# A change to a kernel

A Trainium2 kernel in raw Bass. Each change is traced through the code before it is run; then its result is given, and at the end why.

## The inputs

From the reference program:

~~~python
kernel_name = 'mk_hybrid_d2_jaxref_r8_120c12'
~~~

The reference program's inputs, by name, type and shape:

~~~text
L0_attn_a_x: float32 [16, 256, 128]
L0_attn_a_conv1_w: float32 [512, 1, 5]
L0_attn_a_conv1_b: float32 [512]
L0_attn_a_conv2_w: float32 [128, 4, 5]
L0_attn_a_conv2_b: float32 [128]
L0_attn_a_ln0_g: float32 [128]
L0_attn_a_ln0_b: float32 [128]
L0_attn_a_Wq: float32 [4, 128, 128]
L0_attn_a_bq: float32 [4, 128]
L0_attn_a_Wk: float32 [4, 128, 128]
L0_attn_a_bk: float32 [4, 128]
L0_attn_a_Wv: float32 [4, 128, 128]
L0_attn_a_bv: float32 [4, 128]
L0_attn_a_lnA_g: float32 [4, 128]
L0_attn_a_lnA_b: float32 [4, 128]
L0_attn_a_W1: float32 [128, 512]
L0_attn_a_b1: float32 [512]
L0_attn_a_W2: float32 [512, 128]
L0_attn_a_b2: float32 [128]
L0_attn_a_ln2_g: float32 [128]
L0_attn_a_ln2_b: float32 [128]
L0_attn_b_w_qkv: float32 [384, 128]
L0_attn_b_w_proj: float32 [128, 128]
L0_ffn_router_w: float32 [8, 128]
L0_ffn_router_b: float32 [8]
L0_ffn_expert_w: float32 [8, 128, 128]
L0_ffn_expert_b: float32 [8, 128]
L1_attn_a_Wqkv: float32 [128, 384]
L1_attn_a_bqkv: float32 [384]
L1_attn_a_Wo: float32 [128, 128]
L1_attn_a_bo: float32 [128]
L1_attn_b_Wqkv: float32 [384, 128]
L1_attn_b_bqkv: float32 [384]
L1_attn_b_Wo: float32 [128, 128]
L1_attn_b_bo: float32 [128]
L1_attn_b_wq: float32 [8]
L1_attn_b_wk: float32 [8]
L1_ffn_gamma: float32 [128]
L1_ffn_beta: float32 [128]
L1_ffn_Wr: float32 [128, 8]
L1_ffn_br: float32 [8]
L1_ffn_W1: float32 [8, 128, 512]
L1_ffn_b1: float32 [8, 512]
L1_ffn_W2: float32 [8, 512, 128]
L1_ffn_b2: float32 [8, 128]
~~~

## The kernel

This version passes the check below. Parts that the changes do not touch are left out, as marked.

~~~python
from collections import namedtuple
from contextlib import ExitStack
import numpy as np
import concourse.bass as bass
from concourse import mybir
F32 = mybir.dt.float32
BF16 = mybir.dt.bfloat16
U32 = mybir.dt.uint32
I32 = mybir.dt.int32
ALU = mybir.AluOpType
ACT = mybir.ActivationFunctionType
AX = mybir.AxisListType
P = 128
B = 16
N = 256
NT = N // P
C = 128
NH = 16
HD = C // NH
RW = 32
# ... lines 21 to 33 left out
SLOTS = 2 * P
MOST = HALF * P // SLOTS
TILES = 2 * MOST + E - 1
GY = 6
ROWS = TILES * SLOTS
FETCHED = 3
GR = 4
GROUPS = HALF // GR
def semaphores(nc, ctx, prefix, names):
    sems = {n: nc.alloc_semaphore(f"{prefix}_{n}") for n in names.split()}
# ... lines 44 to 59 left out
def spread(ap, n):
    return ap.unsqueeze(len(ap.shape)).broadcast_to([*ap.shape, n])
def column(t, l):
    return t[:, :].rearrange("p (l o) -> p l o", o=1)[:, l, :]
def conv_phase(nc, g):
# ... lines 65 to 73 left out
    QG = P // RW
    SETS = NG // QG
    RING = 3
    with ExitStack() as ctx:
# ... lines 78 to 87 left out
        w2 = sb("w2", [P, NG, 3, RW])
        wr = sb("wr", [P, NG, RW])
# ... lines 90 to 104 left out
        HT, ident, PS = g["HT"], g["ident"], g["PS"]
# ... lines 106 to 121 left out
        def _(sp):
# ... lines 123 to 147 left out
        def _(pool):
# ... lines 149 to 186 left out
        def _(v):
            def expand():
                v.wait_ge(s["w"], first)
                n = NG * NT * MULT
                v.tensor_tensor(w1[0:KR - 1, :, :].rearrange("p g (k c) -> p (g k) c", c=GC), spread(v1[0:KR - 1, :], GC),
                                m1[0:KR - 1, :].unsqueeze(1).broadcast_to([KR - 1, n, GC]), ALU.mult).then_inc(s["w1"], 1)
                n = NG * 3 * NT
                v.tensor_tensor(w2[:, :, :, :].rearrange("p g d (k c) -> p (g d k) c", c=GC), spread(v2[:, :], GC),
                                m2[:, :].unsqueeze(1).broadcast_to([P, n, GC]), ALU.mult).then_inc(s["w2"], 1)
# ... lines 196 to 260 left out
        def _(pe):
# ... lines 262 to 280 left out
            def conv2(i, k):
# ... lines 282 to 286 left out
                for q in range(QG):
                    pe.matmul(bank_y[RW * q:RW * (q + 1), k * n:(k + 1) * n], lhsT=wr[0:KR, QG * k + q, :],
                              rhs=windows(i, QG * k + q), start=True, stop=False, skip_group_check=True)
                for d in range(3):
                    for q in range(QG):
                        last = pe.matmul(bank_y[RW * q:RW * (q + 1), k * n:(k + 1) * n], lhsT=w2[:, QG * k + q, d, :],
# ... lines 293 to 325 left out
        def _(act):
# ... lines 327 to 358 left out
def linear_phase(nc, g):
    U = 4
    K = B * L
    with ExitStack() as ctx:
        s = semaphores(nc, ctx, "la", "zero pkv pq kv q k qs ks kcs ksum kmean km kvm kvbd kv2 kv2s den dens z qc qsn out yz y "
                                      "stats mv ve nm rstd shift un unt h blank late rows")
# ... lines 365 to 392 left out
        HT, ident, PS = g["HT"], g["ident"], g["PS"]
# ... lines 394 to 398 left out
        def rows(i, stored):
            return HT[:, i // (U * L) * U + i % U, :] if stored else h[:, i % U, :]
        def source(i):
            return rows(i, layer(i) == 0)
        def target(i):
            return rows(i, layer(i) == L - 1)
        @block.sync
        def _(sp):
# ... lines 407 to 411 left out
            for u in range(PARTS):
                rows = g["xs"][u].rearrange("(k p f) c -> k p (f c)", p=P, f=SLOTS // P)
                for k in range(TILES):
                    sp.dma_start(rows[k], blank[:, :]).then_inc(s["rows"], 16)
            for k in range(TILES):
                some = slice(k * SLOTS, (k + 1) * SLOTS)
                sp.dma_start(g["xs_back"][some, :], g["blank_rows"][some, :]).then_inc(s["rows"], 16)
            sp.wait_ge(s["late"], 16 * (len(g["late_loads"]) + 1))
            sp.wait_ge(s["rows"], 16 * (PARTS + 1) * TILES)
        @block.gpsimd
        def _(pool):
# ... lines 423 to 449 left out
        def _(v):
# ... lines 451 to 462 left out
            def take_kv(i):
                u = i % U
                bias = g["bkv"][:, layer(i), :].unsqueeze(1).broadcast_to([P, NT, 2 * C])
# ... lines 466 to 516 left out
        def _(pe):
# ... lines 518 to 555 left out
            def values(i):
# ... lines 557 to 560 left out
                for t in range(NT):
                    part, tok = A[u][:, t * C:(t + 1) * C], slice(t * P, (t + 1) * P)
# ... lines 563 to 587 left out
        def _(act):
# ... lines 589 to 645 left out
def ffn_phase(nc, g):
    U = 2
    steps = B // U
    with ExitStack() as ctx:
# ... lines 650 to 662 left out
        X, HT, ident, PS = g["X"], g["HT"], g["ident"], g["PS"]
# ... lines 664 to 668 left out
        gain = g["ln2_g"][:, :].unsqueeze(1).broadcast_to([P, U * NT, C])
        shift = g["ln2_b"][:, :].unsqueeze(1).broadcast_to([P, U * NT, C])
# ... lines 671 to 680 left out
        def _(pool):
# ... lines 682 to 698 left out
        def _(v):
# ... lines 700 to 727 left out
        def _(pe):
# ... lines 729 to 756 left out
        def _(act):
            act.preload_act_table_set("gelu_and_others")
            act.activation(g["identb"][:, :], ident[:, :], ACT.Copy)
            act.activation(g["trib"][:, :], g["tri"][:, 0, 0:P], ACT.Copy)
# ... lines 761 to 779 left out
def moe0_phase(nc, g, name):
# ... lines 781 to 786 left out
    with ExitStack() as ctx:
# ... lines 788 to 809 left out
        X, ident, PS = g["X"], g["ident"], g["PS"]
# ... lines 811 to 814 left out
        first = g["first"][:, :].unsqueeze(1).broadcast_to([P, U * NT, E])
# ... lines 816 to 823 left out
        def _(pool):
# ... lines 825 to 858 left out
        def _(v):
# ... lines 860 to 869 left out
            def prepare(i, par, add_last_bias=lambda: None, beside=lambda k: None):
# ... lines 871 to 886 left out
                bias = g["rb0"][:, :].unsqueeze(1).broadcast_to([P, NT, E])
# ... lines 888 to 954 left out
        def _(pe):
# ... lines 956 to 984 left out
                for u in range(U):
                    if b == 0:
                        finished(pe, s["acc"], ((i * NT + h) * EB - 1) * U + u)
                    else:
                        finished(pe, s["side"], ((i * NT + h - 1) * U + u + 1) * EB - 1)
                    pe.matmul(Y[u][:, b, :], lhsT=rT[:, par, u, h * P:(h + 1) * P],
                              rhs=g["ew0"][:, EB * b:EB * (b + 1), :], start=True, stop=True).then_inc(s["all"], 1)
            def prepare(i, par):
                turn_r(i, par)
                prepare_logits(i, par)
                products(i, par, 0, 0)
                turn_hot(i, par)
                products(i, par, 0, 1)
            def step(i, par, ahead):
                prepare_bias(i)
                if ahead:
                    turn_r(i + 1, 1 - par)
                products(i, par, 1, 0)
                if ahead:
                    prepare_logits(i + 1, 1 - par)
                products(i, par, 1, 1)
                if ahead:
                    products(i + 1, 1 - par, 0, 0)
                    turn_hot(i + 1, 1 - par)
                    products(i + 1, 1 - par, 0, 1)
            rounds(prepare, step)
        @block.scalar
        def _(act):
            def prepare_r(i):
                finished(act, s["rt"], i - 1)
                act.wait_ge(s["shift"], i + 1)
                for u in range(U):
                    for h in range(NT):
                        last = act.activation(r[:, u, h, :], xv[:, i, u, h, :], ACT.Identity, bias=shift[:, u, h:h + 1],
                                              scale=rstd[:, u, h:h + 1])
                last.then_inc(s["r"], 1)
            def prepare_rT(i, par):
                act.wait_ge(s["rt"], i + 1)
                for u in range(U):
                    last = act.activation(rT[:, par, u, :], T[u][:, 0:N], ACT.Copy)
                last.then_inc(s["rT"], 1)
            def prepare_exp(i):
                act.wait_ge(s["d"], i + 1)
                act.activation(dd[:, :, :, :], dd[:, :, :, :], ACT.Exp).then_inc(s["ex"], 1)
            def prepare_wsT(i):
                act.wait_ge(s["wst"], i + 1)
                finished(act, s["bias"], i - 1)
                for u in range(U):
                    last = act.activation(wsT[:, u, :], T[u][0:E, 0:N], ACT.Copy)
                last.then_inc(s["wsT"], 1)
            def prepare(i, par):
                prepare_r(i)
                prepare_rT(i, par)
                prepare_r(i + 1)
                prepare_exp(i)
                prepare_wsT(i)
            def weigh(i, par, h):
                for u in range(U):
                    act.wait_ge(s["all"], ((i * NT + h) * 2 + 1) * U + u + 1)
                    for e in range(EB):
                        act.activation(side[:, par, e, u, h, :], Y[u][:, 1, e * C:(e + 1) * C], ACT.Copy,
                                       scale=hot[:, par, u, h, EB + e:EB + e + 1]).then_inc(s["side"], 1)
            def step(i, par, ahead):
                act.wait_ge(s["ws"], i + 1)
                finished(act, s["added"], i - 2)
                weigh(i, par, 0)
                if ahead:
                    prepare_rT(i + 1, 1 - par)
                    prepare_exp(i + 1)
                weigh(i, par, 1)
                if ahead:
                    prepare_wsT(i + 1)
                if i + 2 < steps:
                    prepare_r(i + 2)
            rounds(prepare, step)
Routing = namedtuple("Routing", "s s1 s2 pos te tef clear consts stats aggr root residual scaled turn_rows take_rows "
                                "logits biased choose exps count ranks place scatter")
def attention_phase(nc, g, name, scale=1.0, norm_eps=None, weights=False, bias=False, causal=False, keep_max=False,
                    deflate=False, route=None, tail=False, table=False):
    G = 4
# ... lines 1065 to 1071 stand in the diff
    if keep_max:
        AHEAD0, AHEAD1, AHEAD2 = 4, 3, 2
        NSB, EXPS = 3, 1
        if causal:
            AT = {"rt": 0, "rT": 1, "minus1": 0, "turn1": 2, "take1": 4, "oT1": 3, "qkv": 4, "raw": 4,
                  "ot": 6, "y": 7, "minus0": 11, "turns": 8, "kT": 9, "qT": 9, "yt": 10, "yT": 10,
                  "oT0": 13, "proj": 12, "turn0": 13, "take0": 14, "x": 12, "stats": 5, "aggr": 9,
                  "rstd": 11, "r": 12, "newton": 0, "unit": 1, "wn": 2, "hi": 3, "lo": 3, "sq": 7,
                  "ss": 9, "affine": 10, "root": 13}
        else:
            AT = {"rt": 0, "rT": 0, "minus1": 0, "turn1": 2, "take1": 2, "oT1": 3, "qkv": 4, "raw": 5,
                  "ot": 6, "y": 6, "minus0": 11, "turns": 9, "kT": 8, "qT": 8, "yt": 10, "yT": 10,
                  "oT0": 13, "proj": 12, "turn0": 13, "take0": 13, "x": 13, "stats": 10, "aggr": 10,
                  "rstd": 9, "r": 9, "newton": 0, "unit": 1, "wn": 1, "hi": 2, "lo": 1, "sq": 5,
                  "ss": 7, "affine": 8, "root": 14}
    else:
        AHEAD0, AHEAD1, AHEAD2 = 3, 2, 1
        NSB, EXPS = 4, 2
        AT = {"vsq": 0, "stats": 2, "aggr": 3, "rstd": 5, "vv": 2, "r": 9, "oT1": 1, "ot": 5, "y": 4,
              "rt": 8, "rT": 8, "yv": 5, "qkv": 9, "raw": 5, "dot": 10, "yd": 10, "sq": 10,
              "turns": 13, "qT": 14, "kT": 14, "oT0": 12, "yt": 14, "yT": 14, "ss": 13, "affine": 12,
              "proj": 15, "x": 15, "root": 0, "newton": 3, "unit": 5, "hi": 5, "lo": 6}
    GROUP_AT = 3
    EARLY = 4 if keep_max else 0
    UNIT_AT = {2 * i + 3: i for i in range(GROUPS)}
    LAST_UNIT = 2 * GROUPS + 1
    CHOICE_AT = {(LAST_UNIT + 1, 3): 0, (LAST_UNIT + 1, 6): 1, (LAST_UNIT + 1, 9): 2, (LAST_UNIT + 1, 12): 3}
    TAIL_AT = {((0, 1, 2, 4, 6, 8)[i // 3], 3 + 5 * (i % 3)): i for i in range(HALF)}
    n_prob = NT * N - (P if causal else 0)
    SEG = 3 if causal else NT
    seg_len = P if causal else N
    with ExitStack() as ctx:
        s = semaphores(nc, ctx, name, "zero consts stats mv vareps rstd r rt rT qkv0 qkv1 raw0 raw sq ss sse ln root nwa "
                                      "nwb nwc rn unit wn hi lo kt qt kT qT top mx seg nhi0 nhi1 nlo0 nlo1 turn0 turn1 qh0 "
                                      "qh1 sc exp tri pv oT0 oT1 ot den y vsq vv vmax vinv yv dot dotv vd yd yt yT proj xb x"
                                      + " tg0 tg1 tg2 tg3 tg4 tg5 tcm1 tcm" * tail
                                      + " rb0 rb1 cps cs tps vconst vtab" * table)
        def sb(nm, shape, dt=F32):
            return ctx.enter_context(nc.sbuf_tensor(name + nm, shape, dt))
        half = sb("half", [P, NT])
        eps = sb("eps", [P, NT])
        st = sb("st", [P, NT, 6])
        mv = sb("mv", [P, NT, 2])
        ve = sb("ve", [P, NT])
        rstd = sb("rstd", [P, NT])
        r = sb("r", [P, NT, C])
        rT = sb("rT", [P, N])
        wqk = sb("wqk", [P, C])
        qk = sb("qk", [P, NT, 2 * C])
        sq = sb("sq", [P, NT, 2 * C])
        ss = sb("ss", [P, NT, 2 * NH])
        rn = sb("rn", [P, NT, 2 * NH])
        ln = sb("ln", [P, NT, 2 * NH])
        nw = sb("nw", [P, NT, 2 * NH])
        qT = sb("qT", [P, 2, G, N], BF16)
        qM = sb("qM", [P, G, N], BF16)
        kT = sb("kT", [P, 4, G, N], BF16)
        mx = sb("mx", [P, NH, SEG])
        prob = sb("prob", [P, RING, NT * N])
        oT = sb("oT", [P, G, N])
        den = sb("den", [P, NT, NH])
        y = sb("y", [P, NT, C])
        vs = sb("vs", [P, NT, C])
        t = sb("t", [P, NT, C])
        dot = sb("dot", [P, NT, NH])
        vv = sb("vv", [P, NT, NH])
        yT = sb("yT", [P, N])
        X, ident, PS = g["X"], g["ident"], g["PS"]
        parts, va, identb, trib = g["parts"], g["va"], g["identb"], g["trib"]
        wqkv, wo = g[name + "_wqkv"], g[name + "_wo"]
        SB = [PS[:, i, :] for i in range(NSB)]
        if keep_max:
            MB = PS[:, 3:5, :]
            MB0 = [PS[:, 0:2, :] if j % 2 and j < PAIRS - 1 else MB for j in range(PAIRS)]
            OB, M0, M1 = PS[:, 5, :], PS[:, 6, :], PS[:, 7, :]
            bank_qkv, bank_k, bank_q = (M1, M0), M1, M0
        else:
            OB, M0, M1, M2 = PS[:, 4, :], PS[:, 5, :], PS[:, 6, :], PS[:, 7, :]
            bank_qkv, bank_k, bank_q = (M2, M2), M2, M1
        if table:
# ... lines 1152 to 1158 left out
        def lane(h):
            return RW * (h % S)
# ... lines 1161 to 1163 left out
        if table:
            @block.sync
            def _(sp):
                sp.dma_start(g["wtab"][:, :, 0:FF + FJ], g["wtab_in"]).then_inc(s["vtab"], 16)
                sp.wait_ge(s["vconst"], 1)
                sp.dma_start(g["wtab"][:, :, FF + FJ:WROW], vconst[:, :].unsqueeze(1).broadcast_to([E, P, C]))\
                  .then_inc(s["vtab"], 16)
                sp.wait_ge(s["vtab"], 32)
        if route:
            @block.sync
            def _(sp):
# ... lines 1175 to 1180 left out
                rows = g["xs"][0].rearrange("(i h p) c -> p i h c", h=SLOTS // P, p=P)
                for i in range(FETCHED):
                    sp.dma_start(g["gx"][:, i], rows[:, i]).then_inc(route.s[f"gx{i}"], 16)
        @block.gpsimd
        def _(pool):
# ... lines 1186 to 1196 left out
            def prepare_r(b):
# ... lines 1198 to 1203 left out
                if bias:
                    pool.wait_ge(s["r"], b + 1)
                    pool.tensor_tensor(X[:, b], X[:, b], g[name + "_bo"][:, :].unsqueeze(1).broadcast_to([P, NT, C]),
# ... lines 1207 to 1227 left out
            def prepare_wn(b):
                pool.wait_ge(s["consts"], 1)
                pool.wait_ge(s["unit"], b + 1)
                pool.tensor_tensor(qk[:, :, C:2 * C], qk[:, :, C:2 * C], wqk[:, :].unsqueeze(1).broadcast_to([P, NT, C]),
# ... lines 1232 to 1238 left out
            def select(b, j):
                pool.wait_ge(s["exp"], b * NH + 2 * j + 2)
                for h in (2 * j, 2 * j + 1):
                    part = prob[:, h % RING, :].rearrange("p (t n) -> p t n", n=N)[:, :, 0:P]
                    last = pool.affine_select(out=part, in_=part, compare_op=ALU.is_ge, fill=0.0, base=0,
# ... lines 1244 to 1268 left out
            def step(b):
                for h in range(NH):
                    if causal and h % 2:
# ... lines 1272 to 1292 left out
                    if b + AHEAD0 < B:
                        if h == AT["rstd"]:
                            prepare_rstd(b + AHEAD0)
                        if h == AT["r"] and keep_max:
# ... lines 1297 to 1305 left out
            if keep_max:
# ... lines 1307 to 1309 left out
            for b in range(AHEAD1):
                if b + 1 < AHEAD0 and not keep_max:
                    prepare_rstd(b + 1)
                if b == 2 and keep_max:
# ... lines 1314 to 1318 left out
                if b == 1 and keep_max:
# ... lines 1320 to 1339 left out
        def _(v):
# ... lines 1341 to 1384 left out
            def prepare_hi(b):
                v.wait_ge(s["wn" if weights else "unit" if normed else "raw"], b + 1)
                finished(v, s["kt"], b - 2)
                finished(v, s["turn1" if keep_max else "qt"], b - 2)
                for w in range(2):
                    rows = parts[:, b % 2, :, w, :, 0:KEYED].rearrange("p t n (k d) -> p t n k d", d=HD)
                    for t in range(NT):
                        src = qk[:, t, w * C:(w + 1) * C].rearrange("p (n d) -> p n d", d=HD)
                        last = v.tensor_copy(rows[:, t, :, 0:2 + w:1 + w], src.unsqueeze(2).broadcast_to([P, NH, 2, HD]))
                last.then_inc(s["hi"], 1)
            def take_q(b):
                if keep_max:
# ... lines 1397 to 1401 left out
            def prepare_max(b, j):
                v.wait_ge(s["top"], b * PAIRS + j + 1)
                bank = MB if b else MB0[j]
                v.tensor_reduce(mx[:, 2 * j:2 * j + 2, :],
                                bank[:, :, 0:SEG * seg_len].rearrange("p h (s n) -> p h s n", n=seg_len), AX.X,
                                ALU.max).then_inc(s["mx"], 1)
            def prepare_minus(b, half):
                part = slice(half * HN, (half + 1) * HN)
                finished(v, s[("turn0", "turn1")[half]], b - 2)
                v.wait_ge(s["mx"], b * PAIRS + (half + 1) * PAIRS // 2)
                if causal:
# ... lines 1413 to 1415 left out
                hi, lo = (parts[:, b % 2, :, 0, part, KEYED + k] for k in range(2))
# ... lines 1417 to 1420 left out
            def complete_y(b):
                finished(v, s["yt"], b - 1)
                v.wait_ge(s["ot"], b + 1)
                cols = [(M0, M1)[h][:, :].rearrange("p (n r) -> p n r", r=RW) for h in range(NT)]
# ... lines 1425 to 1446 left out
            def complete_x(b):
# ... lines 1448 to 1450 left out
                v.tensor_tensor(X[:, b], X[:, b], M1[:, 0:N].rearrange("p (t c) -> p t c", t=NT),
                                ALU.add).then_inc(s["x"], 1)
            def step(b):
                for h in range(NH):
                    if keep_max and h % 2 == 0 and b + 1 < B:
                        prepare_max(b + 1, h // 2)
                    if keep_max and h == AT["minus1"]:
                        prepare_minus(b, 1)
                    if keep_max and h == AT["minus0"] and b + 1 < B:
# ... lines 1460 to 1479 left out
                    if b + AHEAD0 < B:
# ... lines 1481 to 1484 left out
                        if h == AT["r"] and not keep_max:
# ... lines 1486 to 1498 left out
            def route_step(b, h):
# ... lines 1500 to 1505 left out
                if b - 1 in UNIT_AT and h == 2:
                    route.biased(v, UNIT_AT[b - 1], M1)
                if (b, h) in CHOICE_AT:
                    route.choose(v, 0, CHOICE_AT[b, h])
                if b == LAST_UNIT + 1:
                    if h == 13:
                        route.count(v, 0)
                    if h == 15:
                        route.place(v, 0, 0, M1)
                if b == LAST_UNIT + 2 and h == 8:
                    route.place(v, 0, 1, M1)
# ... lines 1517 to 1529 left out
            for b in range(2):
                prepare_stats(b)
                prepare_aggr(b)
                if not keep_max:
# ... lines 1534 to 1536 left out
            for b in range(2):
                prepare_raw(b)
                if keep_max and b == 1:
# ... lines 1540 to 1542 left out
                if b < AHEAD2 and not (keep_max and b):
                    prepare_hi(b)
                if b + 2 < AHEAD0 and not (keep_max and b):
                    prepare_stats(b + 2)
                    prepare_aggr(b + 2)
                if b == 1 and not keep_max:
                    prepare_r(2)
                if b == 0 and not keep_max:
                    take_q(0)
                    if table:
                        constant_rows()
            if keep_max:
                for j in range(PAIRS):
                    prepare_max(0, j)
                    if j == PAIRS // 2 - 1:
                        prepare_minus(0, 0)
                    if j == PAIRS - 3:
                        prepare_hi(1)
                        prepare_stats(3)
                        prepare_aggr(3)
                    if j == PAIRS - 2:
                        prepare_raw(2)
                take_q(1)
                if normed:
                    prepare_ss(2)
            steps(step)
            complete_y(B - 1)
            if deflate:
                complete_vv(B - 1)
                complete_dot(B - 1)
            complete_x(B - 1)
        @block.tensor
        def _(pe):
            def turned(dst, b, what, groups):
                for i, gg in enumerate(groups):
                    for h in range(NT):
                        last = turn(nc, dst.bitcast(BF16)[:, i * N + h * P:i * N + (h + 1) * P],
                                    parts[:, b % 2, h, what, S * gg:S * gg + S, :], identb[:, :])
                return last
            def prepare_rt(b):
                pe.wait_ge(s["r"], b + 1)
                for h in range(NT):
                    last = turn(nc, M0[:, h * P:(h + 1) * P], r[:, h, :], ident[:, :])
                last.then_inc(s["rt"], 1)
            def prepare_qkv(b, h):
                pe.wait_ge(s["rT"], b + 1)
                pe.matmul(bank_qkv[h][:, 0:3 * C], lhsT=rT[:, h * P:(h + 1) * P], rhs=wqkv[:, :],
                          start=True, stop=True).then_inc(s["qkv1" if h else "qkv0"], 1)
            def turn_k(b):
                pe.wait_ge(s["lo"], b + 1)
                turned(bank_k, b, 1, range(G)).then_inc(s["kt"], 1)
            def turn_q(b):
                pe.wait_ge(s["lo"], b + 1)
                turned(bank_q, b, 0, range(G)).then_inc(s["qt"], 1)
            def turn_minus(b, half):
                pe.wait_ge(s[("nlo0", "nlo1")[half]], b + 1)
                turned(M0, b, 0, range(half * G // 2, (half + 1) * G // 2)).then_inc(s[("turn0", "turn1")[half]], 1)
            def prepare_top(b, j):
                if j == 0:
                    pe.wait_ge(s["kT"], b + 1)
                    pe.wait_ge(s["qT"], b + 1)
                finished(pe, s["mx"], b * PAIRS + j - 1 if b or j == PAIRS - 1 else j - 2)
                bank = MB if b else MB0[j]
                for t in range(NT):
                    keys = (t + 1) * P if causal else N
                    for i in range(2):
                        h = 2 * j + i
                        rows = slice(lane(h), lane(h) + KEYED)
                        last = pe.matmul(bank[:, i, t * seg_len:t * seg_len + keys],
                                         lhsT=qT[rows, b % 2, h // S, t * P:(t + 1) * P],
                                         rhs=kT[rows, b % 4, h // S, 0:keys], start=(t == 0 or not causal),
                                         stop=not causal, skip_group_check=causal)
                if causal:
                    for i in range(2):
                        for at in (0, 2):
                            last = pe.matmul(bank[:, i, at * P:(at + 1) * P], lhsT=identb[:, :], rhs=trib[:, :],
                                             start=False, stop=True, skip_group_check=True)
                last.then_inc(s["top"], 1)
            def scores(b, j):
                if j == 0:
                    pe.wait_ge(s["kT"], b + 1)
                    pe.wait_ge(s["qh0" if keep_max else "qT"], b + 1)
                if j == PAIRS // 2 and keep_max:
                    pe.wait_ge(s["qh1"], b + 1)
                finished(pe, s["exp"], b * NH + 2 * j + 1 - NSB)
                for t in range(NT):
# ... lines 1629 to 1640 stand in the diff
                        pe.wait_ge(s["vconst"], 1)
                    finished(pe, s["oT1"], b - 1)
                    pe.wait_ge(s["raw"], b + 1)
                if gg == G // 2:
                    pe.wait_ge(s["oT0"], b + 1)
                if causal:
                    pe.wait_ge(s["tri"], b * PAIRS + 2 * gg + 2)
                else:
                    pe.wait_ge(s["exp"], b * NH + S * gg + S)
                for t in range(NT):
                    lo = t * P if causal else 0
                    at = N if t else 0
                    for j in range(S):
                        h = S * gg + j
                        last = pe.matmul(OB[RW * j:RW * (j + 1), gg % 2 * N + lo:gg % 2 * N + N], lhsT=va[:, b % 4, t, h, :],
                                         rhs=prob[:, h % RING, at:at + N - lo], start=(t == 0), stop=(t == NT - 1),
                                         skip_group_check=causal)
                last.then_inc(s["pv"], S)
            def complete_ot(b):
                pe.wait_ge(s["oT1"], b + 1)
                for h in range(NT):
                    for gg in range(G):
                        last = turn(nc, (M0, M1)[h][:, gg * P:(gg + 1) * P], oT[:, gg, h * P:(h + 1) * P], ident[:, :])
                last.then_inc(s["ot"], 1)
            def complete_yt(b):
                pe.wait_ge(s["yd" if deflate else "y"], b + 1)
                for h in range(NT):
                    last = turn(nc, M0[:, h * P:(h + 1) * P], y[:, h, :], ident[:, :])
                last.then_inc(s["yt"], 1)
            def complete_proj(b):
                pe.wait_ge(s["yT"], b + 1)
                for h in range(NT):
                    last = pe.matmul(M1[:, h * C:(h + 1) * C], lhsT=yT[:, h * P:(h + 1) * P], rhs=wo[:, :],
                                     start=True, stop=True)
                last.then_inc(s["proj"], 1)
            def group(b, h):
                if h % S == GROUP_AT:
                    if h > S:
                        products(b, h // S - 1)
                    elif b:
                        products(b - 1, G - 1)
            def step_with_max(b):
                for h in range(NH):
# ... lines 1684 to 1689 stand in the diff
                    if h == AT["rt"] and b + AHEAD1 < B:
                        prepare_rt(b + AHEAD1)
                    if h == AT["turn1"]:
                        if b + AHEAD1 < B:
                            pe.wait_ge(s["rT"], b + AHEAD1 + 1)
                        turn_minus(b, 1)
                    if h == AT["qkv"] and b + AHEAD1 < B:
                        if route and b - 1 in UNIT_AT:
                            pe.wait_ge(route.s["lgb"], UNIT_AT[b - 1] + 1)
                        if route and b == LAST_UNIT + 2:
                            pe.wait_ge(route.s["rb"], 1)
                        if b >= 2:
                            pe.wait_ge(s["x"], b - 1)
                        else:
                            pe.wait_ge(s["kT"], b + 2)
                        prepare_qkv(b + AHEAD1, 0)
                        pe.wait_ge(s["qh1"], b + 1)
                        prepare_qkv(b + AHEAD1, 1)
                    if h == AT["ot"] and b:
                        if b + AHEAD1 < B:
                            pe.wait_ge(s["raw"], b + AHEAD1 + 1)
                        else:
                            pe.wait_ge(s["qh1"], b + 1)
                            pe.wait_ge(s["x"], b - 1)
                        complete_ot(b - 1)
                    if h == AT["turns"] and b + AHEAD2 < B:
                        if b:
                            pe.wait_ge(s["y"], b)
                        else:
                            pe.wait_ge(s["raw"], AHEAD1 + 1)
                        turn_k(b + AHEAD2)
                        turn_q(b + AHEAD2)
                    if h == AT["yt"] and b:
                        if b + AHEAD2 < B:
                            pe.wait_ge(s["qT"], b + AHEAD2 + 1)
                        complete_yt(b - 1)
                    if h == AT["proj"] and b:
                        if b + AHEAD2 < B:
                            pe.wait_ge(s["kT"], b + AHEAD2 + 1)
                        complete_proj(b - 1)
                    if h == AT["turn0"] and b + 1 < B:
                        if b:
                            pe.wait_ge(s["yT"], b)
                        else:
                            pe.wait_ge(s["qT"], AHEAD2 + 1)
                        turn_minus(b + 1, 0)
                    if route and h == 14 and b in UNIT_AT:
                        pe.wait_ge(s["x"], b)
                        route.turn_rows(pe, UNIT_AT[b], M1)
                    if route and h == 1 and b - 1 in UNIT_AT:
                        route.logits(pe, UNIT_AT[b - 1], M1)
                    if route and h == 14 and b == LAST_UNIT + 1:
                        pe.wait_ge(s["x"], b)
                        route.ranks(pe, 0, M1)
            def step_plain(b):
                for h in range(NH):
                    if h % 2:
                        scores(b, h // 2)
                    group(b, h)
                    if h == AT["ot"] and b:
                        if b > 1:
                            pe.wait_ge(s["yT"], b - 1)
                            pe.wait_ge(s["x"], b - 1)
                        else:
                            pe.wait_ge(s["qT"], 2)
                        complete_ot(b - 1)
                    if h == AT["rt"] and b + AHEAD1 < B:
                        finished(pe, s["y"], b - 1)
                        prepare_rt(b + AHEAD1)
                    if h == AT["qkv"] and b + AHEAD1 < B:
                        if b:
                            pe.wait_ge(s["kT"], b + 1)
                        else:
                            pe.wait_ge(s["raw"], 2)
                        prepare_qkv(b + AHEAD1, 0)
                        pe.wait_ge(s["raw0"], b + AHEAD1 + 1)
                        prepare_qkv(b + AHEAD1, 1)
                    if h == AT["turns"] and b + AHEAD2 < B:
                        if b:
                            pe.wait_ge(s["y"], b)
# ... lines 1770 to 1796 left out
            if keep_max:
# ... lines 1798 to 1824 left out
                pe.wait_ge(s["yT"], B - 1)
            else:
# ... lines 1827 to 1842 left out
                pe.wait_ge(s["yT"], B - 1)
# ... lines 1844 to 1849 left out
        def _(act):
            act.preload_act_table_set("natural_log_exp_and_others")
            def prepare_rT(b):
                act.wait_ge(s["rt"], b + 1)
                finished(act, s["qkv1"], b - 1)
                act.activation(rT[:, :], M0[:, 0:N], ACT.Copy).then_inc(s["rT"], 1)
# ... lines 1856 to 1865 left out
            def take_minus(b, half):
                act.wait_ge(s[("turn0", "turn1")[half]], b + 1)
                act.activation(qM[:, half * G // 2:(half + 1) * G // 2, :].rearrange("p g n -> p (g n)"),
                               M0.bitcast(BF16)[:, 0:G // 2 * N], ACT.Copy).then_inc(s[("qh0", "qh1")[half]], 1)
# ... lines 1870 to 1884 left out
            def complete_yT(b):
                act.wait_ge(s["yt"], b + 1)
                finished(act, s["proj"], b - 1)
                act.activation(yT[:, :], M0[:, 0:N], ACT.Copy).then_inc(s["yT"], 1)
            def step(b):
                for h in range(NH):
                    if h % EXPS == EXPS - 1 and (b or h >= EARLY):
                        exps(b, h + 1 - EXPS)
                    if h == AT["root"] and normed:
                        if keep_max and b + AHEAD1 < B:
                            prepare_root(b + AHEAD1)
                        if not keep_max and b + AHEAD2 < B:
# ... lines 1897 to 1899 left out
                    if keep_max and h == AT["take1"]:
# ... lines 1901 to 1905 left out
                    if h == AT["yT"] and b:
# ... lines 1907 to 1909 left out
                    if keep_max and h == AT["take0"] and b + 1 < B:
                        take_minus(b + 1, 0)
                    if route and b in UNIT_AT:
                        if h in (11, 13):
                            route.scaled(act, UNIT_AT[b], (h - 11) // 2)
                        if h == 15:
                            route.take_rows(act, UNIT_AT[b], M1)
                    if route and b == LAST_UNIT + 1 and h == 5:
# ... lines 1918 to 1920 left out
            if keep_max:
# ... lines 1922 to 1943 left out
def routing(nc, ctx, g, name, back=False):
# ... lines 1945 to 1991 left out
    first = g["first"][:, :].unsqueeze(1).broadcast_to([P, HALF, E])
    bias = g["rb1"][:, :].unsqueeze(1).broadcast_to([P, GR, E])
    ZEROED = 11
    def part(i):
        u, gi = divmod(i, GROUPS)
        return u, slice(gi * GR, (gi + 1) * GR)
# ... lines 1998 to 2048 left out
    def scaled(act, i, side):
        u, _ = part(i)
# ... lines 2051 to 2057 left out
    def residual(v, i):
        u, _ = part(i)
# ... lines 2060 to 2065 left out
    def turn_rows(pe, i, bank):
        pe.wait_ge(s["n"], 2 * i + 2)
        finished(pe, s["nT"], i - 1)
        for t in range(GR):
            last = turn(nc, bank[:, t * P:(t + 1) * P], n[:, i // GROUPS, i % GROUPS * GR + t, 0:C], ident[:, :])
        last.then_inc(s["nt"], 1)
    def take_rows(act, i, bank):
        act.wait_ge(s["nt"], i + 1)
        finished(act, s["lgm"], i - 2)
        act.activation(nT[:, i % 2, :], bank, ACT.Identity, bias=g["beta"][:, 0:1],
                       scale=g["gamma"][:, 0:1]).then_inc(s["nT"], 1)
    def logits(pe, i, bank):
        pe.wait_ge(s["nT"], i + 1)
        finished(pe, s["lgb"], i - 1)
        for t in range(GR):
            last = pe.matmul(bank[:, t * E:(t + 1) * E], lhsT=nT[:, i % 2, t * P:(t + 1) * P], rhs=g["rw1"][:, :],
                             start=True, stop=True)
        last.then_inc(s["lgm"], 1)
    def biased(v, i, bank):
# ... lines 2085 to 2087 left out
        v.tensor_tensor(lg[:, ts, :], bank[:, 0:GR * E].rearrange("p (t e) -> p t e", e=E), bias, ALU.add)\
# ... lines 2089 to 2132 left out
            v.tensor_tensor(ab[:, 8:, :], h1[:, :, :], h2[:, :, :], ALU.add).then_inc(s["both"], 1)
# ... lines 2134 to 2158 left out
    def place(v, u, part, M):
        rank = M[:, 0:HALF * E].rearrange("p (t e) -> p t e", e=E)
        total = M[:, HALF * E:HALF * E + E]
        many = g["many"][:, :].unsqueeze(1).broadcast_to([P, E, MOST])
        number = g["number"][:, :].unsqueeze(2).broadcast_to([P, TILES, E])
        if part == 0:
# ... lines 2165 to 2178 left out
            v.tensor_tensor(ge[:, :, :], number, nb[:, 8:].unsqueeze(1).broadcast_to([P, TILES, E]),
                            ALU.is_ge).then_inc(s["ge"], 1)
            v.wait_ge(s["base"], u + 1)
            v.tensor_tensor(t1[:, :, :], rank, base[:, :].unsqueeze(1).broadcast_to([P, HALF, E]),
# ... lines 2183 to 2210 left out
def sparse_phase(nc, g, name, route, out=None):
# ... lines 2212 to 2227 left out
    with ExitStack() as ctx:
# ... lines 2229 to 2248 left out
        X, ident, PS = g["X"], g["ident"], g["PS"]
# ... lines 2250 to 2253 left out
        xt_rows = [rows.rearrange("(i h p) c -> p i h c", h=T2, p=P) for rows in xs]
        yt_rows = [rows.rearrange("(i h p) c -> p i h c", h=T2, p=P) for rows in ys]
# ... lines 2256 to 2277 left out
        def _(sp):
# ... lines 2279 to 2340 left out
        def _(pool):
# ... lines 2342 to 2376 left out
        def _(v):
# ... lines 2378 to 2384 left out
            def take_out(q):
# ... lines 2386 to 2388 left out
                v.tensor_tensor(yo[:, q % RING], DN[:, 0:T2 * C].rearrange("p (h c) -> p h c", h=T2),
                                weights_of(q)[:, FF + FJ:WROW].unsqueeze(1).broadcast_to([P, T2, C]), ALU.add).then_inc(s["y"], 1)
# ... lines 2391 to 2463 left out
        def _(pe):
# ... lines 2465 to 2514 left out
        def _(act):
# ... lines 2516 to 2547 left out
def build(nc, d, out):
    with ExitStack() as ctx:
# ... lines 2550 to 2554 left out
        g["PS"] = ctx.enter_context(nc.psum_tensor("PS", [P, 8, 512], F32))
        g["parts"] = sb("parts", [P, 2, NT, 2, NH, RW], BF16)
        g["va"] = sb("va", [P, 4, NT, NH, RW])
        g["identb"] = sb("identb", [P, P], BF16)
        g["trib"] = sb("trib", [P, P], BF16)
# ... lines 2560 to 2564 left out
        g["xs"] = [nc.dram_tensor(f"rows_in{u}", (ROWS, C), F32, kind="Internal").ap() for u in range(PARTS)]
        g["xs_back"] = nc.dram_tensor("rows_marked", (ROWS, C + 2), F32, kind="Internal").ap()
        g["blank_rows"] = d["blank_rows"]
        g["z"] = nc.dram_tensor("rows_back", (2 * HALF * P + ROWS, C), F32, kind="Internal").ap()
        g["ys"] = [nc.dram_tensor(f"rows_out{u}", (ROWS, C), F32, kind="Internal").ap() for u in range(PARTS)]
        def const(name, shape, when="loads"):
            g[name] = sb("k_" + name, shape)
            full = g[name][tuple(slice(None) for _ in shape)]
# ... lines 2573 to 2591 left out
        with ExitStack() as kept:
            route = routing(nc, kept, g, "m1a")
            attention_phase(nc, g, "a1", scale=HD ** -0.5, bias=True, causal=True, keep_max=True, route=route)
            sparse_phase(nc, g, "m1a", route)
        with ExitStack() as kept:
            route = routing(nc, kept, g, "m1b", back=True)
            attention_phase(nc, g, "a2", norm_eps=1e-6, weights=True, bias=True, keep_max=True, route=route, tail=True)
# ... lines 2599 to 2613 left out
def tables():
# ... lines 2615 to 2623 left out
    freqs = np.repeat(np.arange(N, dtype=np.float32)[:, None] * inv[None, :].astype(np.float32), 2, axis=-1)
# ... lines 2625 to 2634 left out
    t["blank_rows"] = np.zeros((ROWS, C + 2), np.float32)
    t["blank_rows"][:, C] = HALF * P + np.arange(ROWS)
# ... lines 2637 to 2640 left out
def conv_weights(w1, b1, w2, b2):
# ... lines 2642 to 2661 left out
    res[sh * gc] = np.repeat(b2.reshape(ng, 1, gc), NT, axis=1)
    bias = np.repeat(b1.reshape(ng, 1, gc, MULT).transpose(0, 1, 3, 2), NT, axis=1)
# ... lines 2664 to 2715 left out
~~~

## The check

Each version is built for the chip and then run in the instruction-level simulator with its race detector on. The run must end, and the outputs must be finite and agree with the reference within bounds. A version can fail by a data race, a semaphore race, a deadlock, NaN or inf, wrong values, a read of memory that it has not written, or a refusal by the build. The simulator fills memory that was never written with NaN and refuses most reads of bytes that still belong to an earlier tile.

## Change 1, to the kernel above

~~~diff
--- before.py
+++ after.py
@@ -1065,7 +1065,8 @@
     S = NH // G
     RING = 8
     KEYED = 3 * HD
-    ROWS = KEYED + (2 if keep_max else 0)
+    FILLED = range(B - 6 if causal else 1, B)
+    FILL_AT = (0, 2, 12, 14)
     HN = NH // 2
     PAIRS = NH // 2
     normed = norm_eps is not None
@@ -1629,12 +1630,16 @@
                     lo = t * P if causal else 0
                     at = N if t else 0
                     for h in (2 * j, 2 * j + 1):
-                        rows = slice(lane(h), lane(h) + ROWS)
+                        rows = slice(lane(h), lane(h) + RW)
                         src = qM[rows, h // S, lo:N] if keep_max else qT[rows, b % 2, h // S, lo:N]
                         last = pe.matmul(SB[(b * NH + h) % NSB][:, at:at + N - lo],
                                          lhsT=kT[rows, b % 4, h // S, t * P:(t + 1) * P], rhs=src, start=True, stop=True)
                         if t == NT - 1:
                             last.then_inc(s["sc"], 1)
+            def fill():
+                for _ in range(2):
+                    pe.matmul(M0[:, N:2 * N], lhsT=identb[:, :], rhs=trib[:, :].unsqueeze(1).broadcast_to([P, NT, P]),
+                              start=True, stop=True)
             def products(b, gg):
                 if gg == 0:
                     if table and b == 0:
@@ -1684,6 +1689,8 @@
                     if h % 2 == 0:
                         if b or h >= EARLY:
                             scores(b, h // 2)
+                        if b in FILLED and h in FILL_AT:
+                            fill()
                         if b + 1 < B:
                             prepare_top(b + 1, h // 2)
                     group(b, h)
~~~

### Trace

1. The hunks, in order.
- Hunk 1 removes the local `ROWS` and adds `FILLED` and `FILL_AT = (0, 2, 12, 14)`.
- Hunk 2 widens the contraction rows of `scores` from `ROWS` to `RW`; it reads `kT` and `qM` or `qT`, and writes `SB`.
- Hunk 2 also adds `fill()`: two matmuls into `M0[:, N:2 * N]` from `identb` and `trib`, with no wait and no increment.
- Hunk 3 calls `fill()` in `step_with_max`, between `scores` and `prepare_top`.

2. Does a remaining `ROWS` inside the function now resolve to the module value? The only printed use is the replaced line; uses in left-out lines cannot be seen.

3. Row widening. `KEYED` is 24 and `RW` is 32, so rows 26..31 (with `keep_max`) or 24..31 (plain) join the contraction. `turned` transposes `parts[:, b % 2, h, what, S * gg:S * gg + S, :]`, all 32 columns of four heads, giving 128 partitions. `take_minus` copies all partitions into `qM`. The added rows therefore hold `parts` columns that the old transposes already read. Whether those columns are zero is decided by the initialisation of `parts`, which is left out.

4. Legality of `fill`. Both operands are bf16 in SBUF; the moving side is a broadcast of shape [128, 2, 128], 256 columns, into 256 fp32 columns of bank 6. `identb` and `trib` are written in `ffn_phase`, earlier. The Trainium skill does not say whether a zero step on a moving operand is refused, so this stays a small open risk.

5. `start=True` clears the written-bits of bank 6. Users of `M0` are transposes and `prepare_qkv` with `start=True, stop=True`; none of them accumulates, so no printed sum is lost.

6. The bank rule. The Trainium skill, "PSUM — Partial Sum Buffer", states that two engines on one bank and quadrant collide even on disjoint columns. Each `fill` needs every earlier reader of `M0` finished, and every later reader ordered after it. Later readers wait on a later PE increment, and the same title states matmuls complete in program order. The earlier readers are the question.

7. Phase `a1`, causal: `FILLED` is b = 10..15.
- h = 0: the last reader is `take_minus(b, 0)`. `scores(b, 0)` runs `pe.wait_ge(s["qh0" ...], b + 1)` just before, which covers it.
- h = 2: `prepare_rt(b + 3)` ran at h = 0 (`"rt": 0`, for b ≤ 12), and `prepare_rT` reads `M0[:, 0:N]` at ScalarE step `"rT": 1`. The explicit `pe.wait_ge(s["rT"], b + AHEAD1 + 1)` stands at `turn1`, after `fill` in the same h.

8. Does `scores` close h = 2 indirectly? For b = 10, j = 1, NSB = 3: `finished(pe, s["exp"], 160 + 3 - 3)`, index 160, the exp of head 0. In the ScalarE step, `exps` comes first in each h, so the exp of head 0 precedes `prepare_rT(13)` at h = 1. No wait before `fill` covers that copy. The previous `prepare_top` waits on `kT`, `qT` and `mx`, none issued after it on ScalarE. The body of `finished` is left out; a value of 161 matches its use elsewhere. The read of bank 6 and the two fill matmuls are unordered for b = 10, 11, 12.

9. h = 12 in `a1`: `complete_yt(b - 1)` wrote `M0` at h = 10 and `complete_yT` reads at ScalarE h = 10. `scores(b, 6)` waits on exp index 16b + 10, which is issued before `complete_yT` in that same h. `pe.wait_ge(s["yT"], b)` comes only at h = 13. `group` at h = 11 waits on `tri` count 8b + 4 and no later exp. This is a second unordered pair.

10. h = 14 in `a1`: `turn_minus(b + 1, 0)` at h = 13, `take_minus` at ScalarE `"take0": 14`; `scores(b, 7)` waits on exp 16b + 12 only. A third pair, for b ≤ 14.

11. Phase `a2`, non-causal, b = 1..15. `"rT": 0` is issued after the exp of head 0, so h = 2 is again uncovered; `"take0": 13` follows exp 12, so h = 14 is too.

12. Bytes. The three readers take bytes 0..1023 of the bank (256 fp32, or 512 bf16); `fill` writes bytes 1024..2047. The wider readers are ordered: `complete_y` reads all of `M0` at h = 7 in `a1` (h = 6 in `a2`) and `pe.wait_ge(s["y"], b)` precedes h = 12; `prepare_raw` is awaited at `ot` and `take_q` at `yt`. So the conflicts are by bank, not by address.

13. Weighing. Steps 8 to 11 give TensorE writes unordered against ScalarE reads of bank 6, first at b = 10, h = 2 of `a1`, resting on printed waits. The check counts a bank conflict as a race. The values question of step 3 would show only at the end. A pass would need detection by address alone. The forecast is a data race.

Verdict before the run: it fails with a data race (chance of passing: 36 in 100).

### Result

The version failed with a data race.

~~~text
PsumBankConflict: PSUM bank conflict (core 0): Activation READ(PS) and the earlier PE WRITE(PS) both use PSUM bank 6, partitions 0-31, and nothing orders them: the earlier instruction is PE instruction #5507 and engine Activation is only synchronized with PE instructions through #5497.
Prior Instruction I-18461 :  PE Matmult out=[dt.float32@PS_set+3328:[[4096, 128], [1, 256]]] in=[dt.bfloat16@trib_set:[[128, 128], [0, 2], [1, 128]], dt.bfloat16@identb_set:[[128, 128], [1, 128]]] start_tensor_calc=True stop_tensor_calc=True tile_size=(128, 128) tile_position=(0, 0) 
Current Instruction I-20353 : ACT Activation wait:S[a1_qkv1]>=13 out=[dt.float32@a1rT_set:[[256, 128], [1, 256]]] in=[dt.float32@PS_set+3072:[[4096, 128], [1, 256]], 0, 1, 0] func=ActivationFunctionType.Copy  update:S[a1_rT]++1
~~~

## Trying a fix

Step 8 found it. PE #5507 is the second matmul of `fill()` at b = 10, h = 2; the Activation read of bank 6 is `prepare_rT(13)`, hence `a1_qkv1` >= 13. Its `rt` wait reaches only #5497, the last turn of `prepare_rt(13)`.

~~~diff
--- before.py
+++ after.py
@@ -1637,7 +1637,9 @@
                         if t == NT - 1:
                             last.then_inc(s["sc"], 1)
-            def fill():
+            def fill(b, h):
+                finished(pe, s["exp"], b * NH + h + 1 - NSB)
                 for _ in range(2):
-                    pe.matmul(M0[:, N:2 * N], lhsT=identb[:, :], rhs=trib[:, :].unsqueeze(1).broadcast_to([P, NT, P]),
+                    pe.matmul(SB[(b * NH + h) % NSB][:, N:2 * N], lhsT=identb[:, :],
+                              rhs=trib[:, :].unsqueeze(1).broadcast_to([P, NT, P]),
                               start=True, stop=True)
             def products(b, gg):
@@ -1688,8 +1690,8 @@
                 for h in range(NH):
                     if h % 2 == 0:
+                        if b in FILLED and h in FILL_AT:
+                            fill(b, h)
                         if b or h >= EARLY:
                             scores(b, h // 2)
-                        if b in FILLED and h in FILL_AT:
-                            fill()
                         if b + 1 < B:
                             prepare_top(b + 1, h // 2)
~~~

The fills leave bank 6 and enter the score bank that `scores` overwrites next. Their `exp` wait is the one `scores` already makes, so old readers are done, and new readers wait for `sc`, after the fills. In the causal case the junk in columns 384 to 511 lies outside `n_prob`. No deadlock is added. The remaining risk is the widened contraction, whose extra `parts` columns likely hold zeros but are initialised in left-out lines. Chance of passing: 82 in 100.

The patched version passed the check.

The pass confirms that the fills, now in the bank that `scores` overwrites next, are ordered against its readers, and that the rows widened to `RW` give values within bounds; the patched version was not run on a chip. The patch cures the fault and keeps all four fill places. It orders the fills behind no further `exp`: each `fill` now makes the wait itself, at the count `scores` used already, and before the patch the fill stood after that same wait in TensorE order. Neither hunk was tested alone.

## Why change 1 failed

The rule is exclusive use of a PSUM bank and quadrant by one engine at a time; it comes from the message and the Trainium skill, "PSUM — Partial Sum Buffer". Before the change, `pe.wait_ge(s["rT"], b + AHEAD1 + 1)` at `turn1` guarded the next `M0` write. The `fill()` at h = 2 writes the bank ahead of that wait, and the read's own `rt` wait covers no TensorE instruction after `prepare_rt`.

That skill page says disjoint columns still collide on trn2 when the accesses overlap in time, raising status 1004 and corrupting reads, so a chip is exposed (not run).

The trace in hindsight. Step 8 decided it; step 6 supplied the bank rule. Step 9 is false where it says that `pe.wait_ge(s["yT"], b)` comes only at h = 13: `complete_proj(b - 1)` makes that wait at h = 12, though still after `fill()`, so the pair stands. Step 11 leaves out h = 12 of `a2`, where the same pair is open, since `"yt"` and `"yT"` are 10 there too.

Step 4's doubt is settled for the build: the message shows the `[0, 2]` step accepted. Step 3 rested on the left-out initialisation of `parts`; the patched version keeps the `RW` rows and matches the reference in the simulator. Step 8 guessed the body of `finished`; the wait `>=13` fits index 12 plus one. Step 13's doubt is settled: detection is by bank. The pairs of steps 9 to 11 were not reached in the failing run, and the patched version has none of them, since its fills no longer write bank 6.

To carry over. When a matmul is added into unused columns of a PSUM bank, list every ScalarE and VectorE access to that bank in the quadrants the matmul writes. Where no barrier stands between them, each must be ordered on one side of it, directly or through another engine: either TensorE waits for the access before the new matmul, not later in the same step, or the access waits for a TensorE increment made by the new matmul, by a later one or by a later drain.
